# A change to a kernel

A Trainium2 kernel in raw Bass. Each change is traced through the code before it is run; then its result is given, and at the end why.

## The inputs

The reference program's inputs, by name, type and shape:

~~~text
x: float32 [32, 128, 128]
ctx_1024: float32 [32, 128, 128]
L0_attn_W_in: float32 [128, 642]
L0_attn_conv_w: float32 [4, 1, 384]
L0_attn_conv_b: float32 [384]
L0_attn_dt_bias: float32 [2]
L0_attn_A_log: float32 [2]
L0_attn_D: float32 [2]
L0_attn_norm_scale: float32 [256]
L0_attn_W_out: float32 [256, 128]
L0_xattn_wq: float32 [128, 128]
L0_xattn_wk: float32 [128, 128]
L0_xattn_wv: float32 [128, 128]
L0_xattn_wo: float32 [128, 128]
L0_ffn_router_w: float32 [8, 128]
L0_ffn_gate_w: float32 [8, 512, 128]
L0_ffn_up_w: float32 [8, 512, 128]
L0_ffn_down_w: float32 [8, 128, 512]
~~~

## The kernel

This version passes the check below. Parts that the changes do not touch are left out, as marked.

~~~python
from contextlib import ExitStack
import concourse.bass as bass
from concourse import mybir
F32 = mybir.dt.float32
F32R = mybir.dt.float32r
BF16 = mybir.dt.bfloat16
I32 = mybir.dt.int32
ALU = mybir.AluOpType
ACT = mybir.ActivationFunctionType
AX_X = mybir.AxisListType.X
P = 128
EPS = 1e-5
# ... lines 13 to 21 left out
def build(nc, t, out):
    NB, S, D = t["x"].shape
    DI = t["L0_attn_W_out"].shape[0]
    NH = t["L0_attn_D"].shape[0]
    TAPS, _, CC = t["L0_attn_conv_w"].shape
    NS = (CC - DI) // 2
    NPAIR = NB // 2
    assert (S, D, DI, NH, TAPS, NS) == (P, P, 2 * P, 2, 4, 64)
# ... lines 30 to 34 left out
    with ExitStack() as ctx:
        own = [ctx]
        def sb(name, shape, dt=F32):
            return own[-1].enter_context(nc.sbuf_tensor(name, shape, dt))
        def sem(name):
            return ctx.enter_context(nc.semaphore(name))
        def sem2(name):
            return [sem(name + "0"), sem(name + "1")]
        bank = [ctx.enter_context(nc.psum_tensor(f"bank{i}", [P, 512], F32)) for i in range(8)]
        ident = sb("ident", [P, P])
        x_nat = sb("x_nat", [P, NB, D])
        minus_half = sb("minus_half", [P, 2])
        eps_pool = sb("eps_pool", [P, 2])
        spare_pool = sb("spare_pool", [1, 1])
        spare_dve = sb("spare_dve", [1, 1])
        xr = [[sb(f"xr{p}{j}", [P, D]) for j in range(2)] for p in range(2)]
# ... lines 51 to 56 left out
        TOPK = 2
        TOKENS = NB * S
        CAP = TOKENS + P
        WIDE = D + 2
        rw_nat = sb("rw_nat", [NE, D])
        rw_T = sb("rw_T", [P, NE])
        before = sb("before", [P, P], BF16)
# ... lines 64 to 67 left out
        place = sb("place", [P, NB, TOPK])
        row = [[sb(f"row{p}{k}", [P, 2, WIDE]) for k in range(TOPK)] for p in range(2)]
# ... lines 70 to 75 left out
        top_f = [sb(f"top_f{p}", [P, 2, TOPK]) for p in range(2)]
        hot = [sb(f"hot{p}", [P, 2, TOPK, NE]) for p in range(2)]
        both = [sb(f"both{p}", [P, 2, NE], BF16) for p in range(2)]
        pos = [sb(f"pos{p}", [P, 2, NE]) for p in range(2)]
        picked = [sb(f"picked{p}", [P, 2, TOPK, NE]) for p in range(2)]
        slot_f = [sb(f"slot_f{p}", [P, 2 * TOPK]) for p in range(2)]
        slot_i = [sb(f"slot_i{p}", [P, 2 * TOPK], I32) for p in range(2)]
# ... lines 83 to 90 left out
        after = sb("after", [P, P], F32R)
# ... lines 92 to 101 left out
        w_out = sb("w_out", [P, NH, D])
# ... lines 103 to 128 left out
        pr = [[sb(f"pr{p}{j}", [P, D]) for j in range(2)] for p in range(2)]
# ... lines 130 to 136 left out
        wx_nat = {k: sb(f"{k}_nat", [P, D]) for k in ("wq", "wk", "wv", "wo")}
        wx_T = {k: sb(f"{k}_T", [P, D]) for k in ("wq", "wk", "wv", "wo")}
# ... lines 139 to 141 left out
        a_in = [sb(f"a_in{p}", [P, 2, 2, D]) for p in range(2)]
# ... lines 143 to 166 left out
        NTILE = TOKENS * TOPK // P + NE - 1
# ... lines 168 to 171 left out
        parts = nc.dram_tensor("parts", (TOKENS * TOPK + 2 * NE * P, D), F32, kind="Internal").ap()
        tile_no = sb("tile_no", [P, 1])
        ntile = sb("ntile", [P, NE])
        sums = [sb(f"sums{i}", [P, 4 + NE]) for i in range(4)]
        e_part = sb("e_part", [P, NE])
        coef = sb("coef", [P, NE])
        passed = sb("passed", [P, NE])
        passed_c = sb("passed_c", [P, NE])
        tile_e = sb("tile_e", [P, 1])
        tile_r = sb("tile_r", [P, 1])
        tile_rc = sb("tile_rc", [P, 2])
        tile_tab = sb("tile_tab", [1, 2, P], I32)
        tile_row, tile_col = tile_tab[:, 0, :], tile_tab[:, 1, :]
        experts_ws = ExitStack()
        own.append(experts_ws)
        w_rest = sb("w_rest", [P, NE - 2, 3, FC, P])
        w_nat += [[w_rest[:, b, k, :, :] for k in range(3)] for b in range(NE - 2)]
        w_all = sb("w_all", [P, 3, NE * F])
        xs_in = [sb(f"xs_in{q}", [P, WIDE]) for q in range(DEPTH)]
        w_place = [sb(f"w_place{q}", [P, 2]) for q in range(DEPTH)]
        half_x = [sb(f"half_x{q}", [P, D]) for q in range(DEPTH)]
        xeT = [sb(f"xeT{q}", [P, P]) for q in range(DEPTH)]
        w_now = [sb(f"w_now{q}", [P, 2, F]) for q in range(DEPTH)]
        sg = [sb(f"sg{q}", [P, F]) for q in range(2)]
        hid = [sb(f"hid{q}", [P, F]) for q in range(2)]
        y_out = [sb(f"y_out{q}", [P, D]) for q in range(DEPTH)]
        part_i = [sb(f"part_i{q}", [P, 1], I32) for q in range(DEPTH)]
        experts_ws.close()
        own.pop()
# ... lines 201 to 210 stand in the diff
        f_o = [sb(f"f_o{q}", [P, 4, D]) for q in range(NQ)]
        s_w = sem("weights_loaded")
        s_win, s_cb, s_cw = sem("w_in_loaded"), sem("conv_bias_loaded"), sem("conv_weights_loaded")
        s_xl = f_ld = [sem(f"x_or_parts_loaded{g}") for g in range(NB // 4)]
        s_pool = sem("pool_consts")
        s_prep = sem("dve_prep")
        s_xtr = sem("x_transposed")
        s_xT = sem("xT_ready")
        s_dtps = sem("dt_psum")
        s_dt = sem("dt_ready")
        s_dtx = sem("dt_exp")
        split_hi, split_lo = sem("split_hi"), sem("split_lo")
        bc_ps, z_ps, x_ps = sem("bc_ps"), sem("z_ps"), sem2("x_ps")
        t_bc_r, z_ev, t_x_r = sem("t_bc_r"), sem("z_ev"), sem2("t_x_r")
        bc_gated, x_gated, xdt_r = sem("bc_gated"), sem2("x_gated"), sem2("xdt_r")
        ua_r, sg_ps, e_r = sem2("ua_r"), sem2("sg_ps"), sem2("e_r")
        w_raw, w_r = sem2("w_raw"), sem2("w_r")
        y_ps, y_r, sq_r = sem2("y_ps"), sem2("y_r"), sem2("sq_r")
        o_ps, o_ev, sq_added = sem2("o_ps"), sem2("o_ev"), sem2("sq_added")
        rg_r = sem("rg_r")
        ln_x, ln_s, ln_v, ln_r, ln_d = sem("ln_x"), sem("ln_s"), sem("ln_v"), sem("ln_r"), sem("ln_done")
        ln_e = sem("ln_e")
        s_wx = sem("attn_weights_loaded")
        s_wT = sem("attn_weights_T")
        s_wTr = sem("attn_weights_T_ready")
        a_ld = sem2("a_loaded")
        tr_ps, aT_r, qk_ps, qa_r, q_st, v_ps, v_r = (sem(n) for n in ("tr_ps", "aT_r", "qk_ps", "qa_r", "q_split", "v_ps", "v_r"))
        scr_w, st_ld = sem2("scratch_written"), [sem2(f"stack_loaded{p}") for p in range(2)]
        s_ps, red = sem2("s_ps"), sem("red")
        nm_s, nmT_ps, nmT_r, max_ld = sem("nm_split"), sem("nmT_ps"), sem("nmT_r"), sem2("max_rows_loaded")
        t_ps, p_r, pv_ps = sem("t_ps"), sem("p_r"), sem("pv_ps")
        lnz, inv_r, an_r, o2_ps = (sem(n) for n in ("ln_of_sum", "inv_r", "an_r", "o2_ps"))
        spare_w = sem("spare_written")
        early_done = sem("early_phases_done")
        c3, rw_ld = sem("consts3"), sem("rw_loaded")
        pad_w = sem("pad_rows_written")
        row_c, r_tr, r_T, r_lg = sem("row_copied"), sem("r_tr"), sem("r_T"), sem("r_logits")
        rt, r_ex, r_cnt, r_slot, sc_d = sem("rt_chain"), sem("r_ex"), sem("r_cnt"), sem("r_slot"), sem2("scattered")
        tab, tab_ps = sem("table_chain"), sem("table_turned")
        wn_ld = [sem(f"expert_loaded{b}") for b in range(2)] + [sem("other_experts_loaded")]
        wn_tr, wn_taken = sem("wn_tr"), [sem(f"wn_taken{k}") for k in range(3)]
        xs_ld = [sem(f"xs_loaded{q}") for q in range(DEPTH)]
        m_tr, m_x, m_place, m_g, m_u = (sem(n) for n in ("m_tr", "m_x", "m_place", "m_g", "m_u"))
# ... lines 254 to 260 stand in the diff
            eng.drain().then_inc(early_done, 1)
            eng.wait_ge(early_done, 5)
        turned = ((bank[1], bank[2], bank[3]), (bank[4], bank[5], bank[6]))
        C0 = D
        def wait(eng, s, v):
            if not isinstance(v, int) or v > 0:
                eng.wait_ge(s, v)
        rest_of_qk = qk_rest[:, :, :].rearrange("p a (j s) -> p (a j) s", s=S)
        def part_of_qk(p, i):
            return qk_part[p][:, :, :, i, :].rearrange("p a j s -> p (a j) s")
        def wait_apart(eng, s, v, written=0):
            eng.wait_ge(s, v)
            if eng is nc.gpsimd:
                wait(eng, spare_w, written)
                nc.gpsimd.tensor_tensor(spare_pool[:, :], minus_half[0:1, 0:1], minus_half[0:1, 0:1], ALU.add).then_inc(spare_w, 1)
            else:
                nc.vector.memset(spare_dve[:, :], 0.0)
        def tiles(eng, *steps):
            def rounds(turn):
                for u in range(DEPTH):
                    for step, ahead in steps:
                        i = turn * DEPTH + u + ahead
                        if not isinstance(turn, int) or 0 <= i < NTILE:
                            step(i, (u + ahead) % DEPTH, turn + (u + ahead) // DEPTH)
            rounds(-1)
            rounds(0)
            with eng.Fori(1, ROUNDS - 1) as turn:
                rounds(turn)
            rounds(ROUNDS - 1)
            rounds(ROUNDS)
        def rounds_of_pairs(eng, half, turn_first):
            def a_round(n, p, turn):
                for j in range(2):
                    half(n, p, turn, j, lambda k: not isinstance(n, int) or 0 <= n + k < NPAIR)
            for n in range(-1, 4):
                a_round(n, n % 2, n // 2)
            with eng.Fori(2, NPAIR // 2 - 1) as i:
                a_round(i * 2, 0, i)
                a_round(i * 2 + 1, 1, i)
            for n in range(NPAIR - 2, NPAIR):
                a_round(n, n % 2, n // 2)
            turn_first()
            last_half(half, 0)
        def last_half(half, i):
            n = NPAIR + i // 2
            half(n, n % 2, n // 2, i % 2, lambda k: 0 <= n + k < NPAIR)
        def pair_at(n, p, turn, k):
            return n + k, (p + k) % 2, turn + (p + k) // 2
        def pairs(eng, body):
            body(0, 0, True, True, 0)
            body(1, 1, True, True, 0)
            with eng.Fori(1, NPAIR // 2 - 1) as i:
                body(i * 2, 0, True, True, i)
                body(i * 2 + 1, 1, True, True, i)
# ... lines 315 to 321 stand in the diff
                sp.dma_start(x_nat[:, 4 * g:4 * g + 4, :], x_rows[:, 4 * g:4 * g + 4, :]).then_inc(s_xl[g], 16)
            load_x(0)
            sp.dma_start(w_in[:, :], t["L0_attn_W_in"]).then_inc(s_win, 16)
            sp.dma_start(cb[:, :], t["L0_attn_conv_b"][None, :].to_broadcast([P, CC])).then_inc(s_cb, 16)
            load_x(1)
            load_x(2)
            sp.dma_start(cw[:, :, :].rearrange("p k c -> p (k c)"),
                         t["L0_attn_conv_w"].rearrange("k a c -> a (k c)").to_broadcast([P, TAPS * CC])).then_inc(s_cw, 16)
            for g in range(3, NB // 4):
                load_x(g)
            for k in ("wq", "wk", "wv", "wo"):
                sp.dma_start(wx_nat[k][:, :], t["L0_xattn_" + k]).then_inc(s_wx, 16)
            sp.dma_start(rw_nat[:, :], t["L0_ffn_router_w"]).then_inc(rw_ld, 16)
            sp.wait_ge(c3, C2N)
            for e in range(NE):
                sp.dma_start(slots[e * CAP:(e + 1) * CAP, :].rearrange("(b p) w -> p b w", p=P),
                             pad_rows[:, e:e + 1, :].to_broadcast([P, CAP // P, WIDE])).then_inc(pad_w, 16)
            sp.dma_start(slots[PAD_ROW:PAD_ROW + NE * P, :].rearrange("(b p) w -> p b w", p=P), pad_rows[:, NE:2 * NE, :]).then_inc(pad_w, 16)
            def load_a(n, p):
                if isinstance(n, int):
                    sp.wait_ge(ln_d, min(n + 1, NPAIR))
                if not isinstance(n, int) or n >= 2:
                    sp.wait_ge(tr_ps, n - 1)
                sp.dma_start(a_in[p][:, 0, :, :], x_nat[:, bass.ds(n * 2, 2), :]).then_inc(a_ld[p], 16)
                sp.dma_start(a_in[p][:, 1, :, :], ctx_rows[:, bass.ds(n * 2, 2), :]).then_inc(a_ld[p], 16)
            def spread(n, p, k):
                sp.wait_ge(q_st, 3 * n + 3)
                if isinstance(n, int) and n < 2:
                    ones_beside(p)
                w = scr[p]
                sp.dma_start(w[0, 0:2 * NPART, :, :].rearrange("i r s -> r i s"),
                             qk_part[p][:, 0, :, :, :].rearrange("r j i s -> r (j i) s")).then_inc(scr_w[p], 16)
                for j in range(2):
                    for slot, parts_ in ((0, NPART), (NPART, 2)):
                        sp.dma_start(w[1, 5 * j + slot:5 * j + slot + parts_, :, :].rearrange("i r s -> r i s"),
                                     qk_part[p][:, 1, j, 0:parts_, :]).then_inc(scr_w[p], 16)
                sp.wait_ge(scr_w[p], k * 80 + 80)
            def restack(n, p, j):
                if not isinstance(n, int) or n >= 2:
                    sp.wait_ge(t_ps, 8 * n - 12 + 4 * j)
                for s_ in range(NPART):
                    for a, first in ((0, NPART * j), (1, 5 * j + s_)):
                        sp.dma_start(stack[p][a][24 * s_:24 * s_ + 24, j, :, :],
                                     scr[p][a, first:first + NPART, :, :].rearrange("i (d h) s -> (i d) h s", h=HEADS)).then_inc(st_ld[p][j], 16)
            def ones_beside(p):
                sp.dma_start(stack[p][1][KROWS:KROWS + NMAX, :, :, :].rearrange("r j h s -> r (j h) s"),
                             ones_rows[0:NMAX, None, 0:S].to_broadcast([NMAX, 2 * HEADS, S])).then_inc(max_ld[p], 16)
# ... lines 369 to 379 left out
            def load_weight(e, k):
                src = srcs[k][bass.ds(e, 1), :, :] if not isinstance(e, int) else srcs[k][e:e + 1, :, :]
                src = src.rearrange("e (c f) d -> f (e c) d" if k < 2 else "e h (c f) -> h (e c) f", c=FC)
                if isinstance(e, int):
                    sp.dma_start(w_nat[e][k][:, :, :], src).then_inc(wn_ld[e], 16)
                else:
                    sp.dma_start(w_rest[:, bass.ds(e - 2, 1), k, :, :].rearrange("p e c f -> p (e c) f"), src).then_inc(wn_ld[2], 16)
# ... lines 387 to 389 left out
            sp.wait_ge(ln_d, NPAIR)
            with sp.Fori(1, NPAIR // 2 - 1) as i:
# ... lines 392 to 399 left out
            hand_over(sp)
            sp.wait_ge(tab, TABN)
            cols, rows_at = {}, {}
            def find_places(i, q, turn):
                if q == 0:
                    for table, most, to in ((tile_col, (NE - 1) * F, cols), (tile_row, PAD_ROW + (NE - 1) * P, rows_at)):
                        _, got = nc.values_load_multi_w_load_instructions(
                            table[0:1, bass.ds(i, DEPTH)], engines=[mybir.EngineType.SP], min_val=0, max_val=most,
                            skip_runtime_bounds_check_because="the table holds columns and rows of tiles in these bounds")
                        for k in range(DEPTH):
                            to[k] = got[k]
                    if isinstance(i, int) and i == 0:
                        for k in range(3):
                            sp.wait_ge(wn_taken[k], NE)
            def load_tile(i, q, turn):
                wait(sp, m_u, i - DEPTH + 1)
                wait(sp, m_place, i - DEPTH + 1)
                wait(sp, m_half, i - DEPTH + 1)
                sp.dma_start(w_now[q][:, :, :], w_all[:, 0:2, bass.ds(cols[q], F)]).then_inc(xs_ld[q], 16)
                if isinstance(i, int) and i == 0:
                    for k in range(2):
                        sp.wait_ge(sc_d[k], 16 * 4 * NPAIR // 2)
                sp.dma_start(xs_in[q][:, :], slots[bass.ds(rows_at[q], P), :]).then_inc(xs_ld[q], 16)
            tiles(sp, (find_places, 0), (load_tile, 0))
            for q in range(DEPTH):
                sp.wait_ge(p_sc[q], 16 * len(range(q, NTILE, DEPTH)))
            by_token = parts[0:TOKENS * TOPK, :].rearrange("(k g s m) d -> s k g m d", k=TOPK, s=P, m=4)
            def load_y(g):
                for k in range(TOPK):
                    sp.dma_start(y_in[g % NQ][:, k, :, :], by_token[:, k, g, :, :]).then_inc(f_ld[g % NQ], 16)
            for g in range(NG):
# ... lines 431 to 436 stand in the diff
        def _(pool):
            written = [0]
            def const(tile, fills, value):
                if written[0]:
                    pool.wait_ge(s_pool, written[0])
                nc.gpsimd.memset(tile, value).then_inc(s_pool, 1)
                for op, base, pattern, cm, fill in fills:
                    written[0] += 1
                    pool.wait_ge(s_pool, written[0])
                    nc.gpsimd.affine_select(out=tile, in_=tile, compare_op=op, fill=fill, base=base,
                                            pattern=pattern, channel_multiplier=cm).then_inc(s_pool, 1)
                written[0] += 1
            const(ident_bf[:, :], [(ALU.not_equal, 0, [[-1, P]], 1, 1.0)], 0.0)
            const(ident[:, :], [(ALU.not_equal, 0, [[-1, P]], 1, 1.0)], 0.0)
            const(after_f[:, :], [(ALU.is_gt, 0, [[-1, P]], 1, 0.0)], 1.0)
            const(upto[:, :, :], [(ALU.is_ge, 0, [[0, 2 * NH], [1, P]], -1, 0.0)], 1.0)
            const(future[:, :, :], [(ALU.is_gt, 0, [[0, NH], [-1, P]], 1, 0.0)], NEG)
            const(ones_f[:, :], [], 1.0)
            const(ones_rows[:, :], [], 1.0)
            for p in range(2):
                const(xh[p][:, :, :].bitcast(F32), [], 0.0)
                const(xl[p][:, :, :].bitcast(F32), [], 0.0)
            const(minus_half[:, :], [], -0.5)
            const(eps_pool[:, :], [], EPS)
            assert written[0] == POOL1, written[0]
            for j in range(2):
                const(nm_part[j][:, :, :], [], 0.0)
            const(ones_pad[:, :], [], 0.0)
# ... lines 465 to 485 left out
            const3(nc.gpsimd.iota(place[:, :, :], pattern=[[S, NB], [TOKENS, TOPK]], base=0, channel_multiplier=1, allow_small_or_imprecise_dtypes=True))
            const3(nc.gpsimd.memset(pad_rows[:, :, 0:D + 1], 0.0))
            const3(nc.gpsimd.iota(pad_rows[:, :, D + 1], pattern=[[P, 2 * NE]], base=TOKENS * TOPK, channel_multiplier=1, allow_small_or_imprecise_dtypes=True))
            assert made[0] == C2N
            def ua_step(n, j):
                wait(pool, sg_ps[j], n)
                parts_now = dt_parts[:, bass.ds(n * 2 + j, 1), :, :].bitcast(F32).rearrange("p b i h -> p (b i h)")
                nc.gpsimd.tensor_tensor(ua[j][:, :, :, :].rearrange("p i h s -> p (i h) s"), upto[:, :, :],
                                        parts_now[:, :, None].to_broadcast([P, 2 * NH, S]), ALU.mult).then_inc(ua_r[j], 1)
            def skip_step(n, j):
                pool.wait_ge(w_raw[j], n + 1)
                nc.gpsimd.tensor_tensor(w_sb[j][:, :, :], w_sb[j][:, :, :], d_diag[:, :, :],
                                        ALU.add).then_inc(w_r[j], 1)
# ... lines 499 to 502 left out
            def sum_heads(n, j):
                pool.wait_ge(sq_r[j], n + 1)
                wait(pool, o_ps[j], n)
                nc.gpsimd.tensor_tensor(sq_sum[j][:, :], sq_sb[j][:, 0, :], sq_sb[j][:, 1, :], ALU.add).then_inc(sq_added[j], 1)
# ... lines 507 to 509 left out
            def ln_rstd(n, p, base):
                pool.wait_ge(ln_v, (n + base) * 2 + 2)
                nc.gpsimd.tensor_tensor(v_eps[p][:, :], mv[p][:, :, 1], eps_pool[:, :], ALU.add).then_inc(ln_e, 1)
# ... lines 513 to 535 left out
            def half(n, p, turn, j, has):
                if j == 1 and has(-1):
                    ln_rstd(n - 1, 1 - p, NPAIR)
                if j == 1 and has(-2):
                    for b in range(2):
                        for k in range(TOPK):
# ... lines 542 to 560 left out
        def _(pe):
            def keep_busy(number):
                for _ in range(number):
                    pe.matmul(bank[7][:, :], ident_bf[:, :], ident_bf[:, None, :].to_broadcast([P, 4, P]), start=True, stop=True)
# ... lines 565 to 567 left out
            for g in range(NB // 4):
                keep_busy({0: 0, 3: 6}.get(g, 1))
# ... lines 570 to 572 left out
                for k in range(4):
                    last = pe.transpose(bank[g % 2][:, k * P:(k + 1) * P], x_nat[:, 4 * g + k, :], ident[:, :])
# ... lines 575 to 581 left out
            for k, name in enumerate(("wq", "wk", "wv", "wo")):
                last = pe.transpose(bank[4][:, k * P:(k + 1) * P], wx_nat[name][:, :], ident[:, :])
            last.then_inc(s_wT, 4)
            pe.wait_ge(rw_ld, 16)
            pe.transpose(bank[5][:, 0:NE], rw_nat[:, :], ident[0:NE, 0:NE]).then_inc(s_wT, 1)
            pe.wait_ge(s_prep, PREP_FRONT)
            pe.wait_ge(s_pool, POOL1)
            def front_tr(n, p, k):
# ... lines 590 to 594 left out
                for a in range(2):
                    for j in range(2):
                        last = pe.transpose(bank[0][:, (2 * a + j) * P:(2 * a + j + 1) * P], a_in[p][:, a, j, :], ident[:, :])
# ... lines 598 to 662 left out
            def oo(n, p, j):
# ... lines 664 to 668 left out
                for h in range(NH):
                    pe.matmul(bank[7][:, 0:D], y_sb[j][:, h, :], w_out[:, h, :], start=(h == 0), stop=(h == 1))
                pe.wait_ge(sq_added[j], n + 1)
                pe.matmul(bank[7][:, D:D + 1], sq_sum[j][:, :], ones_f[:, :], start=True, stop=True).then_inc(o_ps[j], 1)
# ... lines 673 to 749 left out
            def out_proj(n, j):
# ... lines 751 to 755 left out
                pe.matmul(bank[7][:, 0:D], att[j][:, :], wx_T["wo"][:, :], start=True, stop=True).then_inc(o2_ps, 1)
            pe.wait_ge(s_wTr, 4)
            pe.wait_ge(s_pool, POOLN)
            def turn_x2(n, p):
                pe.wait_ge(row_c, n + 1)
                wait(pe, v_r, n + 3 if not isinstance(n, int) else min(n + 3, NPAIR))
                for j in range(2):
                    last = pe.transpose(bank[0][:, j * P:(j + 1) * P], row[p][0][:, j, 0:D], ident[:, :])
# ... lines 764 to 817 left out
            def turn_expert(e):
                pe.wait_ge(wn_ld[min(e, 2)], 48 if e < 2 else 48 * (NE - 2))
                for k in range(3):
# ... lines 821 to 823 left out
                    for c in range(FC):
                        last = pe.transpose(turned[e % 2][k][:, c * P:(c + 1) * P], w_nat[e][k][:, c, :], ident[:, :])
                    last.then_inc(wn_tr, 1)
            def turn_table():
                pe.wait_ge(tab, TABN - 1)
                for i in range(2):
                    last = pe.transpose(bank[0][0:1, 2 * P + i * P:3 * P + i * P], tile_rc[:, i:i + 1], ident[:, :])
# ... lines 831 to 840 left out
            pe.wait_ge(tab, TABN)
            def turn_tile(i, q, turn):
                pe.wait_ge(xs_ld[q], turn * 32 + 32)
                wait(pe, m_x, i)
                pe.transpose(bank[0][:, 0:P], xs_in[q][:, 0:D], ident[:, :]).then_inc(m_tr, 1)
            cols = {}
            def find_cols(i, q, turn):
                if q % 2 == 0:
                    first = i - 1 if not isinstance(i, int) or i else 0
                    number = 2 if not isinstance(i, int) or i else 1
                    _, got = nc.values_load_multi_w_load_instructions(
                        tile_col[0:1, bass.ds(first, number)], engines=[mybir.EngineType.PE], min_val=0, max_val=(NE - 1) * F,
                        skip_runtime_bounds_check_because="the table holds min(expert, NE - 1) * F")
                    for k in range(number):
                        cols[k - number + 2] = got[k]
            def gate_up(i, q, turn):
                pe.wait_ge(m_x, i + 1)
                for k, b, s_, free in ((0, bank[1], m_g, m_sg), (1, bank[2], m_u, m_hid)):
                    wait(pe, free, i)
                    for c in range(FC):
                        last = pe.matmul(b[:, c * P:(c + 1) * P], w_now[q][:, k, c * P:(c + 1) * P], xeT[q][:, :], start=True, stop=True)
                    last.then_inc(s_, 1)
            def down(i, q, turn):
                mine = w_all[:, 2:3, bass.ds(cols[1 - q % 2], F)]
                pe.wait_ge(m_hid, i + 1)
                wait(pe, m_y, i)
                for c in range(FC):
                    last = pe.matmul(bank[4][:, 0:D], hid[q % 2][:, c * P:(c + 1) * P], mine[:, 0, c * P:(c + 1) * P],
# ... lines 869 to 878 stand in the diff
            nc.scalar.preload_act_table_set("natural_log_exp_and_others")
            for dst, name in ((a_log, "A_log"), (dt_bias, "dt_bias"), (d_skip, "D")):
                act.dma_start(dst[:, :], t["L0_attn_" + name][None, :].to_broadcast([P, NH])).then_inc(s_w, 16)
            act.dma_start(w_out[:, :, :], t["L0_attn_W_out"].rearrange("(h p) e -> p h e", p=P)).then_inc(s_w, 16)
            with nc.allow_non_contiguous_dma(reason="256 scales, once"):
                act.dma_start(nscale[:, :], t["L0_attn_norm_scale"].rearrange("(h p) -> p h", p=P)).then_inc(s_w, 16)
            for g in range(NB // 4):
                act.wait_ge(s_xtr, g + 1)
                nc.scalar.activation(xT[:, 4 * g:4 * g + 4, :], bank[g % 2][:, :].rearrange("p (b s) -> p b s", b=4),
                                     ACT.Copy).then_inc(s_xT, 1)
            act.wait_ge(s_w, 16 * 5)
            nc.scalar.activation(a_neg[:, :], a_log[:, :], ACT.Exp)
            def hi(n, p):
                if not isinstance(n, int) or n >= 2:
                    act.wait_ge(x_ps[1], n - 1)
                nc.scalar.activation(xh[p][:, :, TAPS - 1:TAPS - 1 + S], xT[:, bass.ds(n * 2, 2), :], ACT.Copy).then_inc(split_hi, 1)
            act.wait_ge(s_pool, POOL1)
            hi(0, 0)
            hi(1, 1)
            act.wait_ge(s_dt, 1)
            nc.scalar.activation(dt_e[:, :, :], dt_v[:, :, :], ACT.Abs).then_inc(s_dtx, 1)
            act.wait_ge(s_dtx, 1)
            nc.scalar.activation(dt_e[:, :, :], dt_e[:, :, :], ACT.Exp, scale=-1.0).then_inc(s_dtx, 1)
            act.wait_ge(s_dtx, 2)
            nc.scalar.activation(dt_e[:, :, :], dt_e[:, :, :], ACT.Ln, bias=1.0).then_inc(s_dtx, 1)
            nc.scalar.preload_act_table_set("exp_and_others")
            def tanh_bc(n):
                act.wait_ge(bc_ps, n + 1)
# ... lines 907 to 1019 left out
            def copy_row(n, p, turn):
                act.wait_ge(ln_d, NPAIR + n + 1)
                wait(act, sc_d[p], turn * 64)
                for k in range(TOPK):
                    nc.scalar.activation(row[p][k][:, :, 0:D], x_nat[:, bass.ds(n * 2, 2), :], ACT.Copy)
                    last = nc.scalar.activation(row[p][k][:, :, D + 1], place[:, bass.ds(n * 2, 2), k], ACT.Copy)
# ... lines 1026 to 1063 left out
                    act.wait_ge(wn_tr, e * 3 + k + 1)
                    if e == 1 and k == 1:
                        act.wait_ge(wn_taken[k], 1)
                    nc.scalar.activation(w_all[:, k, e * F:(e + 1) * F], turned[e % 2][k][:, :], ACT.Copy).then_inc(wn_taken[k], 1)
            rounds_of_pairs(act, half, lambda: turn_expert(0))
            hand_over(act)
            last_half(half, 1)
            turn_expert(1, (0,))
            last_half(half, 2)
            turn_expert(1, (1, 2))
            turn_expert(2, (0,))
            last_half(half, 3)
            turn_expert(2, (1, 2))
            turn_expert(3, (0, 1, 2))
            nc.scalar.preload_act_table_set("silu_and_others")
            for e in range(4, NE):
                turn_expert(e)
            def turn_copy(i, q, turn):
                act.wait_ge(m_tr, i + 1)
                wait(act, m_u, i - DEPTH + 1)
                wait(act, m_y, i - DEPTH + 1)
                nc.scalar.activation(xeT[q][:, :], bank[0][:, 0:P], ACT.Copy).then_inc(m_x, 1)
                nc.scalar.activation(half_x[q][:, :], xs_in[q][:, 0:D], ACT.Copy, scale=0.5).then_inc(m_half, 1)
            def silu(i, q, turn):
                act.wait_ge(m_g, i + 1)
                wait(act, m_hid, i - 1)
                nc.scalar.activation(sg[q % 2][:, :], bank[1][:, :], ACT.Silu).then_inc(m_sg, 1)
            tiles(act, (turn_copy, 1), (silu, 0))
# ... lines 1092 to 1102 stand in the diff
            for g in range(NG):
                rstd(g)
                if g:
                    normalise_out(g - 1)
            normalise_out(NG - 1)
        @block.vector
        def _(dve):
            made = [0]
            def prep(ins):
                made[0] += 1
                ins.then_inc(s_prep, 1)
                dve.wait_ge(s_prep, made[0])
            dve.wait_ge(s_win, 16)
            prep(nc.vector.tensor_copy(wz_h[:, :], w_in[:, 0:DI]))
            prep(nc.vector.tensor_tensor(wz_l[:, :], w_in[:, 0:DI], wz_h[:, :].bitcast(F32), ALU.subtract))
            dve.wait_ge(s_cb, 16)
            prep(nc.vector.tensor_copy(cb_part[0][:, :], cb[:, :]))
            prep(nc.vector.tensor_tensor(cb_rest[:, :], cb[:, :], cb_part[0][:, :], ALU.subtract))
            prep(nc.vector.tensor_copy(cb_part[1][:, :], cb_rest[:, :]))
            prep(nc.vector.tensor_tensor(cb_part[2][:, :], cb_rest[:, :], cb_part[1][:, :], ALU.subtract))
            dve.wait_ge(s_pool, 10)
            prep(nc.vector.tensor_scalar(cb_rows[:, :], cb_part[0][:, :], ident[:, 0:1], None, ALU.mult))
            for i in (1, 2):
                prep(nc.vector.scalar_tensor_tensor(out=cb_rows[:, :], in0=cb_part[i][:, :], scalar=ident[:, i:i + 1],
                                                    in1=cb_rows[:, :], op0=ALU.mult, op1=ALU.add))
            dve.wait_ge(s_cw, 16)
            for k in range(TAPS):
                prep(nc.vector.tensor_tensor(wconv[:, k, :], cw[:, k, :], w_in[:, ZX:ZX + CC], ALU.mult))
# ... lines 1131 to 1146 left out
            nc.vector.tensor_tensor(dt_v[:, :, :], bank[6][:, 0:NB * NH].rearrange("p (b h) -> p b h", h=NH),
                                    dt_bias[:, None, :].to_broadcast([P, NB, NH]), ALU.add).then_inc(s_dt, 1)
            for h in range(NH):
                prep(nc.vector.tensor_scalar(w_out[:, h, :], w_out[:, h, :], nscale[:, h:h + 1], None, ALU.mult))
                prep(nc.vector.tensor_scalar(d_diag[:, h, :], ident[:, :], d_skip[:, h:h + 1], None, ALU.mult))
            assert made[0] == PREP, made[0]
            dve.wait_ge(s_dtx, 3)
            nc.vector.scalar_tensor_tensor(out=dt_v[:, :, :], in0=dt_v[:, :, :], scalar=0.0, in1=dt_e[:, :, :],
                                           op0=ALU.max, op1=ALU.add).then_inc(s_dt, 1)
            dve.wait_ge(s_dt, 2)
            nc.vector.tensor_scalar(dt_half[:, :, :], dt_v[:, :, :], 0.5, None, ALU.mult).then_inc(s_dt, 1)
            nc.vector.scalar_tensor_tensor(out=dt_a[:, :, :], in0=dt_v[:, :, :], scalar=-1.0,
                                           in1=a_neg[:, None, :].to_broadcast([P, NB, NH]), op0=ALU.mult,
                                           op1=ALU.mult).then_inc(s_dt, 1)
# ... lines 1161 to 1164 left out
            def gate_bc(n, p):
# ... lines 1166 to 1168 left out
                for half, dst in ((0, b_sb[p][0:NS, :]), (NS, c_sb[p][0:NS, :])):
                    last = nc.vector.scalar_tensor_tensor(out=dst, in0=t_bc[half:half + NS, :], scalar=1.0,
                                                          in1=bank[0][half:half + NS, 0:2 * S], op0=ALU.add, op1=ALU.mult)
                last.then_inc(bc_gated, 1)
            def gate_x(n, j):
                dve.wait_ge(t_x_r[j], n + 1)
                wait(dve, xdt_r[j], n)
                nc.vector.scalar_tensor_tensor(out=x_s[j][:, :], in0=t_x[j][:, :], scalar=1.0, in1=bank[2 + j][:, 0:DI],
                                               op0=ALU.add, op1=ALU.mult).then_inc(x_gated[j], 1)
            def w_step(n, j):
                dve.wait_ge(e_r[j], n + 1)
                wait(dve, y_ps[j], n)
                nc.vector.scalar_tensor_tensor(out=w_sb[j][:, :, :], in0=e_sb[j][:, :, :], scalar=0.25,
                                               in1=bank[4 + j][:, None, 0:S].to_broadcast([P, NH, S]),
                                               op0=ALU.mult, op1=ALU.mult).then_inc(w_raw[j], 1)
            def y_step(n, p, j):
# ... lines 1185 to 1188 left out
                nc.vector.tensor_tensor(y_sb[j][:, :, :], z_sb[p][:, :, j * S:(j + 1) * S],
                                        bank[6][:, 0:NH * S].rearrange("p (h s) -> p h s", h=NH), ALU.mult).then_inc(y_r[j], 1)
            def o_step(n, p, j):
                dve.wait_ge(o_ps[j], n + 1)
                nc.vector.tensor_copy(pr[p][j][:, :], bank[7][:, 0:D])
                nc.vector.tensor_scalar(ss_eps[p][:, j:j + 1], bank[7][:, D:D + 1], EPS, None, ALU.add).then_inc(o_ev[j], 1)
# ... lines 1195 to 1201 left out
            def ln_first(n, p):
                dve.wait_ge(rg_r, n + 1)
                for j in range(2):
                    nc.vector.scalar_tensor_tensor(out=xr[p][j][:, None, :], in0=pr[p][j][:, None, :], scalar=r_gate[p][:, j:j + 1],
                                                   in1=x_nat[:, bass.ds(n * 2 + j, 1), :], op0=ALU.mult, op1=ALU.add).then_inc(ln_x, 1)
            def ln_norm(n, p, base):
                dve.wait_ge(ln_r, n + base + 1)
                for j in range(2):
                    last = nc.vector.tensor_scalar(x_nat[:, bass.ds(n * 2 + j, 1), :], xr[p][j][:, None, :], mv[p][:, j, 0:1],
                                                   r_ln[p][:, j:j + 1], ALU.subtract, ALU.mult)
# ... lines 1212 to 1262 left out
            def split_max(n, j):
                m = n * 2 + j
                dve.wait_ge(red, m * 4 + 4)
                nc.vector.tensor_scalar(nm_part[j][:, 0, :], mx[j][:, :], -1.0, None, ALU.mult).then_inc(nm_s, 1)
                dve.wait_ge(nm_s, m * 2 + 1)
                nc.vector.scalar_tensor_tensor(out=nm_part[j][:, 1, :], in0=mx[j][:, :], scalar=-1.0, in1=nm_part[j][:, 0, :],
                                               op0=ALU.mult, op1=ALU.subtract).then_inc(nm_s, 1)
            def normalise(n, j):
# ... lines 1271 to 1273 left out
                nc.vector.tensor_tensor(att[j][:, :], bank[6][:, 0:P], inv[j][:, :], ALU.mult).then_inc(an_r, 1)
            def residual(n, p, j):
                m = n * 2 + j
                dve.wait_ge(o2_ps, m + 1)
                nc.vector.tensor_tensor(xr[p][j][:, None, :], x_nat[:, bass.ds(m, 1), :], bank[7][:, None, 0:D], ALU.add).then_inc(ln_x, 1)
# ... lines 1279 to 1287 left out
            def route_top(n, p):
# ... lines 1289 to 1292 left out
                link(n, 4, nc.vector.tensor_tensor(ex[p][:, :, 0:NE], lg[p][:, :, :], top[p][:, :, 0:1].to_broadcast([P, 2, NE]), ALU.subtract))
                link(n, 5, nc.vector.tensor_tensor(ex[p][:, :, NE], top[p][:, :, 1], top[p][:, :, 0], ALU.subtract))
            def route_hot(n, p):
                link(n, 6, nc.vector.tensor_copy(top_f[p][:, :, :], top_i[p][:, :, 0:TOPK]))
                link(n, 7, nc.vector.tensor_tensor(hot[p][:, :, :, :].rearrange("p b k e -> p (b k) e"),
                                                   top_f[p][:, :, :].rearrange("p b k -> p (b k)")[:, :, None].to_broadcast([P, 2 * TOPK, NE]),
                                                   iota_e[:, None, :].to_broadcast([P, 2 * TOPK, NE]), ALU.is_equal))
                link(n, 8, nc.vector.tensor_tensor(both[p][:, :, :], hot[p][:, :, 0, :], hot[p][:, :, 1, :], ALU.add))
            def route_count(n, p):
                dve.wait_ge(r_cnt, n + 1)
                link(n, 9, nc.vector.tensor_tensor(pos[p][:, :, :], bank[7][:, C0:C0 + 2 * NE].rearrange("p (b e) -> p b e", e=NE),
                                                   base[:, None, :].to_broadcast([P, 2, NE]), ALU.add))
                link(n, 10, nc.vector.tensor_tensor(base[:, :], bank[7][:, C0 + 2 * NE:C0 + 3 * NE], base[:, :], ALU.add))
            def route_rows(n, p, turn):
                link(n, 11, nc.vector.tensor_tensor(picked[p][:, :, :, :], hot[p][:, :, :, :],
                                                    pos[p][:, :, None, :].to_broadcast([P, 2, TOPK, NE]), ALU.mult))
                link(n, 12, nc.vector.tensor_reduce(slot_f[p][:, :], picked[p][:, :, :, :].rearrange("p b k e -> p (b k) e"), AX_X, ALU.add))
                dve.wait_ge(r_ex, n + 1)
                link(n, 13, nc.vector.tensor_reduce(esum[p][:, :], ex[p][:, :, 0:NE], AX_X, ALU.add))
                wait(dve, sc_d[p], turn * 64)
                link(n, 14, nc.vector.reciprocal(row[p][0][:, :, D], esum[p][:, :]))
                link(n, 15, nc.vector.tensor_tensor(row[p][1][:, :, D], row[p][0][:, :, D], ex[p][:, :, NE], ALU.mult))
# ... lines 1315 to 1362 left out
            nc.vector.tensor_scalar(e_part[:, :], e_base[:, :], -1.0 / P, (P - 1) / (2.0 * P), ALU.mult, ALU.add).then_inc(tab, 1)
# ... lines 1364 to 1374 left out
            link(nc.vector.scalar_tensor_tensor(out=ntile[:, :], in0=base[:, :], scalar=1.0 / P, in1=e_part[:, :], op0=ALU.mult, op1=ALU.add))
            link(nc.vector.tensor_scalar(sums[0][:, 4:4 + NE], ntile[:, :], ROUND, ROUND, ALU.add, ALU.subtract))
            for i, by in enumerate((1, 2, 4)):
                link(nc.vector.tensor_tensor(sums[i + 1][:, 4:4 + NE], sums[i][:, 4:4 + NE], sums[i][:, 4 - by:4 - by + NE], ALU.add))
            link(nc.vector.tensor_scalar(coef[:, :], sums[0][:, 4:4 + NE], -float(P), float(CAP), ALU.mult, ALU.add))
            link(nc.vector.tensor_tensor(passed[:, :], sums[3][:, 4:4 + NE], tile_no[:, 0:1].to_broadcast([P, NE]), ALU.is_le))
            link(nc.vector.tensor_reduce(tile_e[:, :], passed[:, :], AX_X, ALU.add))
            link(nc.vector.tensor_tensor(passed_c[:, :], passed[:, :], coef[:, :], ALU.mult))
            link(nc.vector.tensor_reduce(tile_r[:, :], passed_c[:, :], AX_X, ALU.add))
            link(nc.vector.scalar_tensor_tensor(out=tile_rc[:, 0:1], in0=tile_no[:, :], scalar=float(P), in1=tile_r[:, :],
                                                op0=ALU.mult, op1=ALU.add))
            link(nc.vector.tensor_scalar(tile_rc[:, 1:2], tile_e[:, :], float(NE - 1), float(F), ALU.min, ALU.mult))
            assert at[0] == TABN - 1, at
            dve.wait_ge(tab_ps, 1)
            nc.vector.tensor_copy(tile_tab[:, :, :].rearrange("o i t -> o (i t)"), bank[0][0:1, 2 * P:4 * P]).then_inc(tab, 1)
            for e in range(4, NE):
                turn_expert(e)
            def keep_place(i, q, turn):
                dve.wait_ge(m_x, i + 1)
                wait(dve, m_y, i - DEPTH + 1)
                nc.vector.tensor_copy(w_place[q][:, :], xs_in[q][:, D:D + 2]).then_inc(m_place, 1)
            def mul_up(i, q, turn):
                dve.wait_ge(m_sg, i + 1)
                dve.wait_ge(m_u, i + 1)
                wait(dve, m_o, i - 1)
                nc.vector.tensor_tensor(hid[q % 2][:, :], sg[q % 2][:, :], bank[2][:, :], ALU.mult).then_inc(m_hid, 1)
            def scale_out(i, q, turn):
                dve.wait_ge(m_o, i + 1)
                dve.wait_ge(m_half, i + 1)
                wait(dve, p_sc[q], turn * 16)
                nc.vector.tensor_copy(part_i[q][:, :], w_place[q][:, 1:2])
                nc.vector.scalar_tensor_tensor(out=y_out[q][:, :], in0=bank[4][:, 0:D], scalar=w_place[q][:, 0:1],
                                               in1=half_x[q][:, :], op0=ALU.mult, op1=ALU.add).then_inc(m_y, 1)
            tiles(dve, (keep_place, 1), (mul_up, 0), (scale_out, -1))
# ... lines 1409 to 1415 stand in the diff
                dve.wait_ge(f_pe, g + 1)
                for b in range(4):
                    last = nc.vector.bn_stats(f_st[q][:, b, :], summed(g, b))
# ... lines 1419 to 1437 stand in the diff
                if g + 1 < NG:
                    add_parts(g + 1)
                moments_end(g)
                if g:
                    shift(g - 1)
            shift(NG - 1)
_INS = ["x", "ctx_1024", "L0_attn_W_in", "L0_attn_conv_w", "L0_attn_conv_b", "L0_attn_dt_bias", "L0_attn_A_log",
        "L0_attn_D", "L0_attn_norm_scale", "L0_attn_W_out", "L0_xattn_wq", "L0_xattn_wk", "L0_xattn_wv", "L0_xattn_wo",
        "L0_ffn_router_w", "L0_ffn_gate_w", "L0_ffn_up_w", "L0_ffn_down_w"]
def kernel(**inputs):
    import numpy as _np
    import concourse.bacc as _bacc
    from concourse import mybir as _mybir
    from concourse.bass_utils import run_bass_kernel_spmd as _run
    nc = _bacc.Bacc("TRN2", target_bir_lowering=False, num_devices=1)
    arrays, aps = {}, {}
    for name in _INS:
        a = _np.ascontiguousarray(inputs[name])
        arrays[f"in_{name}_dram"] = a
        aps[name] = nc.dram_tensor(f"in_{name}_dram", a.shape, _mybir.dt.from_np(a.dtype), kind="ExternalInput").ap()
    out = nc.dram_tensor("out_0_dram", inputs["x"].shape, _mybir.dt.float32, kind="ExternalOutput").ap()
    build(nc, aps, out)
    r = _run(nc, [arrays], core_ids=[0])
    return r.results[0]["out_0_dram"]
~~~

## The check

Each version is built for the chip and then run in the instruction-level simulator with its race detector on. The run must end, and the outputs must be finite and agree with the reference within bounds. A version can fail by a data race, a semaphore race, a deadlock, NaN or inf, wrong values, a read of memory that it has not written, or a refusal by the build. The simulator fills memory that was never written with NaN and refuses most reads of bytes that still belong to an earlier tile.

## Change 1, to the kernel above

~~~diff
--- before.py
+++ after.py
@@ -201,10 +201,9 @@
         NG = NB // 4
         NQ = NG
         y_in = [sb(f"y_in{q}", [P, TOPK, 4, D]) for q in range(NQ)]
-        fin = [sb(f"fin{q}", [P, 2, D]) for q in range(NQ)]
+        fin = [sb(f"fin{q}", [P, 1, D]) for q in range(NQ)]
         f_st = [sb(f"f_st{q}", [P, 4, 6]) for q in range(NQ)]
         f_mv = [sb(f"f_mv{q}", [P, 4, 2]) for q in range(NQ)]
-        f_ve = [sb(f"f_ve{q}", [P, 4]) for q in range(NQ)]
         f_r = [sb(f"f_r{q}", [P, 4]) for q in range(NQ)]
         f_s = [sb(f"f_s{q}", [P, 4]) for q in range(NQ)]
         f_b = [sb(f"f_b{q}", [P, 4]) for q in range(NQ)]
@@ -254,7 +253,8 @@
         m_sg, m_hid, m_o, m_y, m_half = (sem(n) for n in ("m_sg", "m_hid", "m_o", "m_y", "m_half"))
         p_sc = [sem(f"parts_scattered{q}") for q in range(DEPTH)]
         assert NQ == NB // 4
-        f_mom, f_pe, f_rc = sem("f_moments"), sem("f_summed_by_pe"), sem("f_inverted")
+        f_mom, f_pe, f_rc, f_nv = sem("f_moments"), sem("f_summed_by_pe"), sem("f_inverted"), sem("f_normalised_by_dve")
+        by_dve = {3: (3,), 5: (3,), 7: (3,)}
         f_c, f_v, f_rr, f_bb, f_n, f_w = sem("f_summed"), sem("f_v"), sem("f_rr"), sem("f_bb"), sem("f_n"), sem("f_written")
         block = ctx.enter_context(nc.Block())
         def hand_over(eng):
@@ -315,7 +315,7 @@
             body(NPAIR - 2, 0, True, False, NPAIR // 2 - 1)
             body(NPAIR - 1, 1, False, False, NPAIR // 2 - 1)
         def summed(g, b):
-            return bank[g][:, b * D:(b + 1) * D] if b < 2 else fin[g % NQ][:, b - 2, :]
+            return bank[g][:, b * D:(b + 1) * D] if b < 3 else fin[g % NQ][:, 0, :]
         @block.sync
         def _(sp):
             def load_x(g):
@@ -431,6 +431,8 @@
                 load_y(g)
             for g in range(NG):
                 sp.wait_ge(f_n, g + 1)
+                if g in by_dve:
+                    sp.wait_ge(f_nv, sorted(by_dve).index(g) + 1)
                 sp.dma_start(out_rows[:, g, :, :], f_o[g % NQ][:, :, :]).then_inc(f_w, 16)
             sp.wait_ge(f_w, 16 * NG)
         @block.gpsimd
@@ -869,10 +871,12 @@
                                      start=(c == 0), stop=(c == FC - 1))
                 last.then_inc(m_o, 1)
             tiles(pe, (turn_tile, 1), (gate_up, 0), (find_cols, 0), (down, -1))
+            for _ in range(6):
+                pe.matmul(bank[7][:, :], ident[:, :], ident[:, None, :].to_broadcast([P, 4, P]), start=True, stop=True)
             for g in range(NG):
                 pe.wait_ge(f_ld[g % NQ], 16 + 32)
                 for k in range(TOPK):
-                    last = pe.matmul(bank[g][:, 0:2 * D], ident[:, :], y_in[g % NQ][:, k, 0:2, :], start=(k == 0), stop=(k == TOPK - 1))
+                    last = pe.matmul(bank[g][:, 0:3 * D], ident[:, :], y_in[g % NQ][:, k, 0:3, :], start=(k == 0), stop=(k == TOPK - 1))
                 last.then_inc(f_pe, 1)
         @block.scalar
         def _(act):
@@ -1092,11 +1096,11 @@
             nc.scalar.preload_act_table_set("sqrt_and_others")
             def rstd(g):
                 act.wait_ge(f_v, g + 1)
-                nc.scalar.activation(f_s[g % NQ][:, :], f_ve[g % NQ][:, :], ACT.Sqrt).then_inc(f_rr, 1)
+                nc.scalar.activation(f_s[g % NQ][:, :], f_mv[g % NQ][:, :, 1], ACT.Sqrt, bias=eps_pool[:, 0:1]).then_inc(f_rr, 1)
             def normalise_out(g):
                 q = g % NQ
                 act.wait_ge(f_bb, g + 1)
-                for b in range(4):
+                for b in range(4 - len(by_dve.get(g, ()))):
                     last = nc.scalar.activation(f_o[q][:, b, :], summed(g, b), ACT.Identity, bias=f_b[q][:, b:b + 1],
                                                 scale=f_r[q][:, b:b + 1])
                 last.then_inc(f_n, 1)
@@ -1409,7 +1413,7 @@
             def add_parts(g):
                 q = g % NQ
                 dve.wait_ge(f_ld[q], 16 + 32)
-                nc.vector.tensor_tensor(fin[q][:, :, :], y_in[q][:, 0, 2:4, :], y_in[q][:, 1, 2:4, :], ALU.add).then_inc(f_c, 1)
+                nc.vector.tensor_tensor(fin[q][:, :, :], y_in[q][:, 0, 3:4, :], y_in[q][:, 1, 3:4, :], ALU.add).then_inc(f_c, 1)
             def moments(g):
                 q = g % NQ
                 dve.wait_ge(f_c, g + 1)
@@ -1419,19 +1423,24 @@
                 last.then_inc(f_mom, 1)
             def moments_end(g):
                 q = g % NQ
-                dve.wait_ge(f_mom, 2 * g + 1)
+                dve.wait_ge(f_mom, g + 1)
                 for b in range(4):
                     last = nc.vector.bn_aggr(f_mv[q][:, b, :], f_st[q][:, b, :])
-                last.then_inc(f_mom, 1)
-                dve.wait_ge(f_mom, 2 * g + 2)
-                nc.vector.tensor_scalar(f_ve[q][:, :], f_mv[q][:, :, 1], EPS, None, ALU.add).then_inc(f_v, 1)
+                last.then_inc(f_v, 1)
             def shift(g):
                 q = g % NQ
                 dve.wait_ge(f_rr, g + 1)
+                dve.wait_ge(f_v, g + 1)
                 nc.vector.reciprocal(f_r[q][:, :], f_s[q][:, :]).then_inc(f_rc, 1)
                 dve.wait_ge(f_rc, g + 1)
                 nc.vector.scalar_tensor_tensor(out=f_b[q][:, :], in0=f_mv[q][:, :, 0], scalar=-1.0, in1=f_r[q][:, :],
                                                op0=ALU.mult, op1=ALU.mult).then_inc(f_bb, 1)
+                if g in by_dve:
+                    dve.wait_ge(f_bb, g + 1)
+                    for b in by_dve[g]:
+                        last = nc.vector.tensor_scalar(f_o[q][:, b, :], summed(g, b), f_r[q][:, b:b + 1], f_b[q][:, b:b + 1],
+                                                       ALU.mult, ALU.add)
+                    last.then_inc(f_nv, 1)
             add_parts(0)
             for g in range(NG):
                 moments(g)
~~~

### Trace

1. The hunks in order.
 - `fin` shrinks to `[P, 1, D]` and `f_ve` goes, so later buffers move down.
 - Semaphore `f_nv` and table `by_dve = {3: (3,), 5: (3,), 7: (3,)}` are added.
 - `summed` takes `bank[g]` for b < 3, else `fin[...][:, 0, :]`.
 - SP waits on `f_nv` before the output DMAs of groups 3, 5 and 7.
 - PE gets six extra matmuls into `bank[7]`, and its sum widens from 2*D to 3*D.
 - ACT `rstd` reads `f_mv[:, :, 1]` with bias `eps_pool[:, 0:1]`; `normalise_out` omits b = 3 in the listed groups.
 - DVE `add_parts` adds only block 3; `moments_end` drops the epsilon add and counts `f_mom` once per group; `shift` waits on `f_v` and does block 3 itself where listed.

2. Coverage of the four blocks. PE sums `y_in[q][:, k, 0:3, :]`, 384 columns, into `bank[g][:, 0:3 * D]`: 1536 of 2048 bytes, one bank. The k = 0 matmul has `start=True` and k = 1 has `stop=True`. DVE adds `3:4` into `fin[q]`; output `[P, 1, D]` matches the inputs. `summed(g, 2)` is columns 256:384, which PE wrote; `summed(g, 3)` is `fin[q][:, 0, :]`. Before `bn_stats`, DVE waits for `f_c` and `f_pe` at g + 1. Every block is written before its read.

3. Could the wider PE write disturb live data, such as `bank[0]` columns 2P:3P that held the turned table? DVE copies those columns into `tile_tab` and then increments `tab`; PE does `pe.wait_ge(tab, TABN)` before its tile loop. For g = 0 it also waits `f_ld` at 48. SP issues those loads only after every `p_sc` wait, hence after the expert outputs were scattered. Those depend on `m_y`, `m_o` and the earlier reads of banks 0, 1, 2 and 4. Closed.

4. The extra matmuls come before any `f_ld` wait. Does someone still use `bank[7]`? The printed late users other than PE are `residual` and `route_count` on DVE. `route_count` precedes the table chain in DVE order, and the chain's `base` comes from it; `tab` at TABN is waited for by PE. The tile loop then also follows DVE's `m_hid` and ACT's `m_sg`, both issued after those engines' earlier phases. Expert turning uses banks 1 to 6, and the tile phase 0, 1, 2 and 4. So nothing overlaps on `bank[7]`. The operands are F32 `ident` on both sides; moving shape `[P, 4, P]` is 512 columns, one bank. Group 7 later writes the same bank from PE with `start=True`; the Trainium skill's PSUM page says matmuls start and complete in program order, and that such a start clears the bank's written bits and overwrites. The dummy data cannot leak into a sum.

5. `f_mom` by hand. `moments(0)` raises it to 1 and `moments_end(0)` waits for 1. Group 3: four increments, wait 4. Group 7: eight, wait 8. The former second increment and its wait of 2g + 2 are both gone, so no stale count remains. That removed wait had ordered `bn_aggr` before the epsilon add on DVE; its replacement must order `bn_aggr` before ACT and before `shift`.

6. `f_v` is now raised by the last `bn_aggr`. ACT waits `f_v` g + 1 before reading variances, and `shift` waits `f_v` g + 1 before reading means. DVE is a strict FIFO engine, and the last of four aggregations carries the increment as in the earlier text. `shift(6)` comes after `moments_end(7)`, so the wait of 7 is met by earlier DVE instructions. One engine is the sole incrementer, so no foreign increment meets a wait. Each group has its own `f_mv`, as NQ = NG, so no later aggregation overwrites it.

7. Is `eps_pool` valid for ACT? Pool writes it with `const(eps_pool[:, :], [], EPS)` just before `assert written[0] == POOL1`. ACT executes `act.wait_ge(s_pool, POOL1)` near its start, and each const waits for the one before. Its tile was taken from the outer context before the workspaces, and no printed line rewrites it. A `[P, 1]` F32 pointer bias is legal, and the ScalarE page of the Trainium skill gives func(scale * in + bias), hence sqrt(var + EPS). The input `[P, 4]` with step 2 matches `f_s`. Values stay the same as before up to rounding.

8. DVE's own normalisation. The input is `fin`, in SBUF, so DVE does not read the PSUM bank ACT is reading for the same group. That closes the bank-collision question. Is `f_b` stale? The Trainium skill warns that a same-engine scalar read after write needs a semaphore; `dve.wait_ge(f_bb, g + 1)` supplies it, and `f_r` was already fenced by `f_rc`. The two pointer scalars are both F32, and shapes are `[P, D]` on each side. x * r + (-mean * r) is the same formula as ACT's.

9. Output blocks: for g = 3 ACT writes b = 0, 1, 2 and DVE writes b = 3, disjoint bytes; for g = 0 ACT writes all four. SP waits `f_n` g + 1 and, at 3, 5 and 7, `f_nv` 1, 2 and 3. DVE reaches `shift(3)`, `shift(5)`, `shift(7)` in that order, the last by the call after the loop. This needs NG = 8; the eight banks and `bank[g]` permit it. A smaller NG would merely leave an entry unused, with the earlier indices intact.

10. Does anything wait in a circle? DVE `shift(g-1)` needs `f_rr` g, which ACT `rstd(g-1)` gives after `f_v` g, already raised. ACT `normalise_out(g-1)` needs `f_bb` g, raised in `shift(g-1)`, which needs nothing from `rstd(g)`. All SP loads are issued before the first output wait. No circle.

11. The moved buffers lie over the closed expert workspace (`w_rest`, `w_all`, others). Could `fin`, `f_st` or `f_o` now cover bytes still read there? The first DVE write follows `f_ld`, which follows all scatters; the last `down` reads `w_all` and precedes `m_o`, `m_y`, `p_sc`. The `w_now` loads precede their matmuls through `xs_ld`. ACT and DVE writes of `f_o` come later still. The shift in addresses is harmless, and space shrinks.

12. The riskiest new access is the early write of `bank[7]`, closed by `pe.wait_ge(tab, TABN)`; next is the scalar read of `f_b`, closed by its `f_bb` wait. No fault was found in the printed lines, so the forecast is a pass. The remaining doubt is in unprinted users of `bank[7]`.

Verdict before the run: it passes the check (chance of passing: 91 in 100).

### Result

The version passed the check. It also gave the right result on a Trainium2 chip.

## Why change 1 passed

A near version failed with a data race:

~~~text
PsumBankConflict: PSUM bank conflict (core 0): Activation READ(bank7) and the earlier DVE READ(bank7) both use PSUM bank 7, partitions 0-31, and nothing orders them: the earlier instruction is DVE instruction #1501 and engine Activation is only synchronized with DVE instructions through #1500.
[cut]
~~~

From that version to this one:

~~~diff
--- before.py
+++ after.py
@@ -255,5 +255,5 @@
         assert NQ == NB // 4
         f_mom, f_pe, f_rc, f_nv = sem("f_moments"), sem("f_summed_by_pe"), sem("f_inverted"), sem("f_normalised_by_dve")
-        by_dve = {3: (3,), 7: (2, 3)}
+        by_dve = {3: (3,), 5: (3,), 7: (3,)}
         f_c, f_v, f_rr, f_bb, f_n, f_w = sem("f_summed"), sem("f_v"), sem("f_rr"), sem("f_bb"), sem("f_n"), sem("f_written")
         block = ctx.enter_context(nc.Block())
~~~

The easiest break was letting DVE normalise a block while ACT reads the same group's sums. `summed(g, b)` returns `bank[g]` for b < 3 and `fin` for b = 3. With `by_dve = {3: (3,), 5: (3,), 7: (3,)}` DVE's `tensor_scalar` reads only `fin`, which is SBUF, while ACT reads blocks 0 to 2 of `bank[g]`. No PSUM bank is shared in that phase.

The near version had `7: (2, 3)`. There `summed(7, 2)` is `bank[7][:, 256:384]`, read by DVE in `shift(7)` after `f_bb` reached 8. ACT's `normalise_out(7)` waits only for that same `f_bb` value and reads blocks 0 and 1 of `bank[7]`; nothing orders the two readers. The message says this: "Activation READ(bank7)" against "DVE READ(bank7)", with ACT synchronized one DVE instruction short. The earlier instruction, DVE #1501, is likely the first `tensor_scalar` after the `f_bb` increment.

The rule is the Trainium skill's PSUM page: two engines on one bank and quadrant collide, reads against reads included. Earlier, `bn_stats` reads of the bank are ordered before ACT through `f_mom`, `f_v` and `f_bb`.

`f_b` is fenced by `dve.wait_ge(f_bb, g + 1)`, and SP's `f_nv` wait covers DVE's block before the output DMA.

The trace in hindsight. Step 8 decided it: DVE's input is `fin`, not the bank ACT reads. Step 4 is incomplete: "Expert turning uses banks 1 to 6, and the tile phase 0, 1, 2 and 4" is right by `turned` and the tile code, but its late-user list, "`residual` and `route_count` on DVE", omits `o_step`, which also reads `bank[7]`; its word "late" keeps it from being false. Steps 4 and 11 leaned on left-out lines for other `bank[7]` users and buffer layout; the passing run, on the simulator and on the chip, settles those doubts for these inputs.

To carry over. When work on part of a PSUM result moves from one engine to another, check which bank each engine reads at the same time: two readers of one bank and quadrant need an order, even at disjoint columns.
